# A change to a kernel

A Trainium2 kernel in raw Bass. Each change is traced through the code before it is run; then its result is given, and at the end why.

## The inputs

From the reference program:

~~~python
kernel_name = 'mk_gnn_resnorm_d2_gnn_r8_50bbb3'
~~~

The reference program's inputs, by name, type and shape:

~~~text
x: float32 [1250, 512]
src: int32 [20000]
dst: int32 [20000]
edge_attr_512: float32 [20000, 512]
L0_gnn_gate_W: float32 [512, 4]
L0_gnn_gate_b: float32 [4]
L0_gnn_Wl: float32 [4, 2, 512, 512]
L0_gnn_bl: float32 [4, 2, 512]
L0_gnn_Wr: float32 [4, 2, 512, 512]
L1_gnn_path_coeffs: float32 [64]
L1_gnn_path_indices: int32 [64, 3]
~~~

## The kernel

This version passes the check below. Parts that the changes do not touch are left out, as marked.

~~~python
import concourse.bass as bass
from concourse import mybir
from contextlib import ExitStack
from itertools import count
F32 = mybir.dt.float32
F32R = mybir.dt.float32r
BF16 = mybir.dt.bfloat16
FP16 = mybir.dt.float16
I32 = mybir.dt.int32
ALU = mybir.AluOpType
ACT = mybir.ActivationFunctionType
AX = mybir.AxisListType
P = 128
N = 1250
NT = (N + P - 1) // P
NP = NT * P
LAST = N - (NT - 1) * P
D = 512
KT = D // P
NE = 4
E = 20000
EP = 125
ET = E // EP
EXT, PATHS = 32, 64
BLK = 4
NB = (ET + BLK - 1) // BLK
TAIL = BLK
G = 8
NG = ET // G
PC = 16
NC = PATHS // PC
CW = PC * EXT
SPANS = [(0, 4), (4, 4), (8, 2)]
EPS = 1e-5
RANKS = 2
TR = (NP + 3 * (P - 1)) // P
SLOTS = RANKS * TR
RING = NT // 2
EXACT = 2048.0
ZV = 6
class Chain:
    def __init__(self, eng, sem):
        self.eng, self.sem, self.n = eng, sem, 0
    def __call__(self, ins, running=0):
        self.n += 1
        ins.then_inc(self.sem, 1)
        if self.n > running:
            self.eng.wait_ge(self.sem, self.n - running)
def experts_stage(nc, ctx, dram, keep):
    def sb(name, shape, dt=F32):
        return ctx.enter_context(nc.sbuf_tensor(name, shape, dt))
    def sem(name):
        return ctx.enter_context(nc.semaphore(name))
    with ExitStack() as first:
        XT = first.enter_context(nc.sbuf_tensor("XT", [P, KT, NP], F32))
    RH, RL = sb("RH", [P, RING, D], F32R), sb("RL", [P, RING, D], F32R)
    ring = nc.sbuf_base - 2 * RING * D * 4
    AGX = keep["shared"][:, :].rearrange("p (k n) -> p k n", k=KT)
    with ExitStack() as first:
        def sb1(name, shape, dt=F32):
            return first.enter_context(nc.sbuf_tensor(name, shape, dt))
        X = sb1("X", [P, NT, D])
        HH = sb1("HH", [P, NT, D], F32R)
        HL = sb1("HL", [P, NT, D], F32R)
        AT = sb1("AT", [P, NT, NP])
    ATR = AT[:, :, :].bitcast(F32R)
    H1 = sb("H1", [P, NE, NT, D])
    hidden_rows = nc.sbuf_base - NE * NT * D * 4
    W = sb("W", [P, NE, 2, KT, D])
# ... lines 70 to 73 left out
    with ExitStack() as first:
        INV = first.enter_context(nc.sbuf_tensor("INV", [P, NP], F32))
        AG1 = first.enter_context(nc.sbuf_tensor("AG1", [P, NP], F32))
    INVB = INV[:, :].bitcast(BF16)
    GLT = INV[0:NE, :]
    AROW = sb("AROW", [P, NP], F32R)
    ATS = sb("ATS", [P, NT, P], F32R)
    BB = sb("BB", [P, 2, D])
    BIASED1 = AG1[:, 0:2 * D].rearrange("p (a d) -> p a d", a=2)
    small = keep["shared"][:, :].rearrange("p (n d) -> p n d", d=D)
    AGN, AGT, OWT, BIASED = small[:, 0, :], small[:, 1, :].rearrange("p (k n) -> p k n", k=KT), small[:, 2, :].rearrange("p (k n) -> p k n", k=KT), small[:, 3, :]
    OWN, BASE = small[:, 4:6, :], small[:, 6:8, :]
    GW = sb("GW", [P, KT, NE])
    GB = sb("GB", [P, NE])
    GL = sb("GL", [P, NT, NE])
    RANK = sb("RANK", [P, NT, NE])
    GM = sb("GM", [P, NT])
    GX = sb("GX", [P, NT])
    STATS = sb("STATS", [P, 6])
    MV = sb("MV", [P, 2])
    RSTD = sb("RSTD", [P, 1])
# ... lines 95 to 114 left out
    ROWS = X[:, 0:5, :].rearrange("p t d -> p (t d)").rearrange("p (a n) -> p a n", a=2)
    blocks = sb("blocks", [1, 2, NT], I32)
    CH = sb("CH", [P, RANKS, NE, NT])
    CH16 = sb("CH16", [P, RANKS, NE, NT], BF16)
    SPREAD, PACKED = INVB[:, 0:NT * ET], INV[0:1, NT * ET // 2:]
    spare = AG1[:, 2 * D:]
    PLACE, TOTAL = (spare[:, i * RANKS * NE * NT:(i + 1) * RANKS * NE * NT].rearrange("p (r e t) -> p r e t", r=RANKS, e=NE) for i in range(2))
    RUN = spare[:, 2 * RANKS * NE * NT:2 * RANKS * NE * NT + RANKS * NE * (NT + 1)].rearrange("p (r e t) -> p r e t", r=RANKS, e=NE)
# ... lines 123 to 125 left out
    OFF = sb("OFF", [P, RANKS, NE])
    STEPS = sb("STEPS", [P, TR])
    HROW = sb("HROW", [P, NE])
    PICK = sb("PICK", [P, RANKS, NT, NE])
    WHERE = sb("WHERE", [P, RANKS, NT])
    WHEREI = sb("WHEREI", [P, RANKS, NT], I32)
    NODE = sb("NODE", [P, NT], I32)
    NODEF = sb("NODEF", [P, NT])
    LIST = sb("LIST", [P, SLOTS, 8], I32)
    ENTRY = sb("ENTRY", [P, RANKS, NT, 8], I32)
    SLOT = sb("SLOT", [1, RANKS, TR, NE])
    EXPERT = sb("EXPERT", [1, 2, SLOTS + 1], I32)
# ... lines 138 to 152 left out
    agg_ps, agg_read = sem("agg_ps"), sem("agg_read")
    rows_ps, rows_ready, rows_stored = sem("rows_ps"), sem("rows_ready"), [sem(f"rows_stored{i}") for i in range(2)]
    chosen_ready, places_ps, entries_ready = sem("chosen_ready"), sem("places_ps"), sem("entries_ready")
    list_made, list_cleared, listed, list_loaded = sem("list_made"), sem("list_cleared"), sem("listed"), sem("list_loaded")
    dense_ps, dense_read, h1_ready, h1_stored = sem("dense_ps"), sem("dense_read"), sem("h1_ready"), sem("h1_stored")
    arow_loaded, turned_ps, turned = sem("arow_loaded"), sem("turned_ps"), sem("turned")
    own_loaded, own_ps, own_read, base_loaded = [sem(f"own_loaded{i}") for i in range(2)], sem("own_ps"), sem("own_read"), sem("base_loaded")
    part_high, part_low, part_used = sem("part_high"), sem("part_low"), sem("part_used")
    near_read, nearT_ps, nearT_read = sem("near_read"), sem("nearT_ps"), sem("nearT_read")
    slot_ps, slot_read, row_ready, row_stored = sem("slot_ps"), keep["slot_read"], sem("row_ready"), [sem(f"row_stored{i}") for i in range(2)]
    slot_bias = [sem(f"slot_bias{i}") for i in range(2)]
    var_ready, std_ready, made = sem("var_ready"), sem("std_ready"), sem("made")
    waited_a, waited_v, waited_t = sem("waited_a1"), sem("waited_v1"), sem("waited_t1")
    chain_v, chain_p = sem("chain_v"), sem("chain_p")
    def hidden(e, s):
        return H1[:, bass.ds(e, 1), s, :].rearrange("p a d -> p (a d)")
    def experts_of(eng, regs, j, row=0):
        eng.load(regs, EXPERT[0:1, row, bass.ds(j, len(regs))])
        return [eng.snap(r, min_val=0, max_val=NE - 1) for r in regs]
    def slots(eng, body):
        for rank in range(RANKS):
            body(rank * TR, 0, rank - 1 if rank else None)
            body(rank * TR + 1, 1, rank)
            with eng.Fori(1, TR // 2 - rank) as turn:
                body(rank * TR + turn * 2, 0, rank)
                body(rank * TR + turn * 2 + 1, 1, rank)
        body(SLOTS - 2, 0, RANKS - 1)
        body(SLOTS - 1, 1, RANKS - 1, True)
    def sync_program(sp):
        def weights(e, l):
            for side, name in enumerate(("Wl", "Wr")):
                sp.dma_start(W[:, NE - 1 - e, side, :, :], dram[name][e, l, :, :].rearrange("(k p) o -> p k o", p=P)).then_inc(w_loaded[e], 16)
        def bias(slot, e, l):
            sp.dma_start(BB[:, slot, :], dram["bl"][e, l, :].partition_broadcast(P)).then_inc(bias_loaded[slot], 16)
        sp.dma_start(keep["src"][:, :], dram["srcT"]).then_inc(idx_loaded, 16)
        sp.dma_start(dst, dram["dstT"]).then_inc(idx_loaded, 16)
        sp.dma_start(keep["path"][:, :], dram["paths"].rearrange("(a n) -> a n", a=1)).then_inc(idx_loaded, 16)
        for (t0, nt), loaded in zip(SPANS, x_loaded):
            whole = min(nt, NT - 1 - t0)
# ... lines 192 to 220 left out
        for j in range(SLOTS):
# ... lines 222 to 224 left out
            if j >= TR + 2 and j < TR + 2 + G:
                t = j - TR - 2
                sp.dma_start(keep["x2"][0:EP, t, :], dram["edge_attr"][t * EP:(t + 1) * EP, :]).then_inc(keep["x2_loaded"], 16)
            sp.dma_start(BB[:, j % 2, :], dram["bl"][bass.ds(e, 1), 1, :].rearrange("e d -> (e d)").partition_broadcast(P)).then_inc(slot_bias[j % 2], 16)
        for loaded in slot_bias:
            sp.wait_ge(loaded, 16 * TR)
    def gpsimd_program(pool):
        step = Chain(pool, chain_p)
        nc.gpsimd.memset(X[:, NT - 1, :], 0.0).then_inc(x_zeroed, 1)
        nc.gpsimd.iota(iota32, [[1, NP]], base=0, channel_multiplier=0).then_inc(iota_i, 1)
        nc.gpsimd.memset(ones16[:, :], 1.0)
        nc.gpsimd.memset(zero16[:, :], 0.0)
        nc.gpsimd.memset(before16[:, :], 1.0)
        step(nc.gpsimd.memset(ident[:, :], 0.0))
        nc.gpsimd.affine_select(out=ident[:, :], in_=ident[:, :], compare_op=ALU.not_equal, fill=1.0,
                                base=0, pattern=[[-1, P]], channel_multiplier=1).then_inc(consts, 1)
        nc.gpsimd.affine_select(out=before16[:, :], in_=before16[:, :], compare_op=ALU.is_gt, fill=0.0,
                                base=0, pattern=[[1, P]], channel_multiplier=-1)
        nc.gpsimd.iota(NODE[:, :], [[P, NT]], base=0, channel_multiplier=1)
        step(nc.gpsimd.memset(LIST[:, :, :], 0))
        nc.gpsimd.memset(LIST[:, :, 2:3], NP).then_inc(list_made, 1)
        pool.wait_ge(list_cleared, 16)
        pool.wait_ge(entries_ready, 1)
        for r in range(RANKS):
            for t in range(NT):
                nc.gpsimd.indirect_dma_start(out=dram["list"], out_offset=bass.IndirectOffsetOnAxis(ap=WHEREI[:, r, t:t + 1], axis=0),
                                             in_=ENTRY[:, r, t, :], in_offset=None).then_inc(listed, 16)
        def fetch(out, rows, j, column, loaded):
            nc.gpsimd.indirect_dma_start(out=out, out_offset=None, in_=rows,
                                         in_offset=bass.IndirectOffsetOnAxis(ap=LIST[:, j, column:column + 1], axis=0)).then_inc(loaded, 16)
        def write(j):
            pool.wait_ge(row_ready, j + 1)
            nc.gpsimd.indirect_dma_start(out=dram["once"] if j < TR else dram["x_mid"], out_offset=bass.IndirectOffsetOnAxis(ap=LIST[:, j, 2:3], axis=0),
                                         in_=BASE[:, j % 2, :], in_offset=None).then_inc(row_stored[j % 2], 16)
        def base(j):
            if j > 1:
                pool.wait_ge(row_stored[j % 2], 16 * (j // 2))
            if j == TR:
                pool.wait_ge(row_stored[1], 16 * (TR // 2))
            fetch(BASE[:, j % 2, :], dram["x"] if j < TR else dram["once"], j, 0, base_loaded)
        pool.wait_ge(list_loaded, 16)
        for stored in rows_stored:
            pool.wait_ge(stored, 16 * (NT // 2))
        fetch(AROW[:, :], dram["counts"].bitcast(F32R), 0, 0, arow_loaded)
        pool.wait_ge(h1_stored, 16 * NE * NT)
        for j in range(2):
            fetch(OWN[:, j, :], dram["hidden"], j, 1, own_loaded[j])
        base(0)
        for j in range(SLOTS):
            if j + 1 < SLOTS:
                pool.wait_ge(turned_ps, j + 1)
                fetch(AROW[:, :], dram["counts"].bitcast(F32R), j + 1, 0, arow_loaded)
            if 0 < j < SLOTS - 1:
                pool.wait_ge(own_ps, j)
                fetch(OWN[:, (j + 1) % 2, :], dram["hidden"], j + 1, 1, own_loaded[(j + 1) % 2])
            if j > 0:
                write(j - 1)
                base(j)
            if j == 1:
                nc.gpsimd.memset(keep["zrow16"][:, :], 0.0).then_inc(keep["zeroed"], 1)
            if 1 < j < NT + 2:
                w = j - 2
                step(nc.gpsimd.iota(keep["numbers"][:, :], [[1, P]], base=w * P, channel_multiplier=0))
                step(nc.gpsimd.tensor_copy(keep["iota_w"][:, w * P:(w + 1) * P], keep["numbers"][:, :]))
        pool.sem_inc(keep["iota_ready"], 1)
        write(SLOTS - 1)
        for stored in row_stored:
            pool.wait_ge(stored, 16 * TR)
    def scalar_program(act):
        n = 0
        for t0, nt in SPANS:
            for k in range(KT):
# ... lines 297 to 308 left out
        with act.Fori(0, NT // 2) as turn:
            for half in range(2):
                w = turn * 2 + half
                act.wait_ge(window_ps, w + 1)
                nc.scalar.copy(degf[:, bass.ds(w * P, P)], ps[:, half * 4 + 2, 2 * P:3 * P]).then_inc(degrees_read, 1)
                for b, (t0, nt) in enumerate(SPANS):
                    last = nc.scalar.copy(AT[:, t0:t0 + nt, bass.ds(w * P, P)], ps[:, half * 4 + b, 0:nt * P].rearrange("p (t n) -> p t n", n=P))
                last.then_inc(window_read, 1)
        def counts_rows(w):
            act.wait_ge(rows_ps, w + 1)
            if w > 1:
                act.wait_ge(rows_stored[w % 2], 16 * (w // 2))
            for b, (t0, nt) in enumerate(SPANS):
                last = nc.scalar.copy(ROWS[:, w % 2, t0 * P:(t0 + nt) * P], ps[:, b, 0:nt * P])
            last.then_inc(rows_ready, 1)
# ... lines 324 to 335 left out
        regs = [act.alloc_register(f"expert_a{i}") for i in range(2)]
        def high(j, e, s):
            if s >= RING:
                act.wait_ge(part_used, j * NT + s - RING + 1)
            act.sem_inc(waited_a, 1)
            nc.scalar.copy(RH[:, s % RING, :], hidden(e, s)).then_inc(part_high, 1)
        def high_of_next(j, e, s):
            act.wait_ge(part_used, j * NT + RING + s + 1)
            act.sem_inc(waited_a, 1)
            nc.scalar.copy(RH[:, s, :], hidden(e, s)).then_inc(part_high, 1)
        def turned_rows(j):
            act.wait_ge(turned_ps, j + 1)
            act.sem_inc(waited_a, 1)
            for b, (t0, nt) in enumerate(SPANS):
                last = nc.scalar.copy(ATS[:, t0:t0 + nt, :], ps[:, 5 + b, 0:nt * P].rearrange("p (t n) -> p t n", n=P))
            last.then_inc(turned, 1)
        def own_rows(j):
            act.wait_ge(own_ps, j + 1)
            act.sem_inc(waited_a, 1)
            nc.scalar.copy(OWT, ps[:, 4, :].rearrange("p (k n) -> p k n", n=P)).then_inc(own_read, 1)
        act.wait_ge(entries_ready, 1)
        act.sem_inc(waited_a, 1)
# ... lines 358 to 363 left out
        def slot(j, half, before, last=False):
# ... lines 365 to 382 left out
        def root(j):
            act.wait_ge(var_ready, j - TR + 1)
            act.sem_inc(waited_a, 1)
            nc.scalar.activation(RSTD[:, :], RSTD[:, :], ACT.Sqrt).then_inc(std_ready, 1)
        slots(act, slot)
        root(SLOTS - 1)
    def vector_program(dve):
        step = Chain(dve, chain_v)
        dve.wait_ge(idx_loaded, 48)
        nc.vector.tensor_copy(srcF[:, 0:ET], keep["src"][:, :])
        nc.vector.memset(srcF[:, ET:], 0.0)
        nc.vector.memset(keep["dstF"][:, ET:], -1.0)
        nc.vector.tensor_scalar(keep["path"][:, :], keep["path"][:, :], EXT, None, ALU.mult)
# ... lines 396 to 436 left out
        def groups_windows():
            row = INV[0:1, :]
            gp3 = row[:, 0:NT * NG].rearrange("p (w g) -> p w g", w=NT)
            step(nc.vector.tensor_reduce(gp3, keep["present"][:, :, :].rearrange("p w (g k) -> p w g k", k=G), AX.X, ALU.max))
            step(nc.vector.tensor_scalar(row[:, 500:500 + NT], STEPS[0:1, 0:NT], 1.0 / P, None, ALU.mult))
            first_and_end(gp3.rearrange("p w g -> p g w"), NT, NG, keep["windows"][:, :, 0], keep["windows"][:, :, 1], row[:, 500:500 + NT], row[:, 520:520 + NT], row[:, 540:540 + NG], row[:, 560:560 + NG], row[:, 600:600 + NT * NG])
        for i in range(len(SPANS)):
            dve.wait_ge(x_loaded[i], 32 if i == len(SPANS) - 1 else 16)
        dve.wait_ge(high_ready, 1)
        def logits():
            dve.wait_ge(gate_loaded, 48)
            dve.wait_ge(gate_ps, 1)
            step(nc.vector.tensor_tensor(GL[:, :, :], ps[:, 7, 0:NT * NE].rearrange("p (t e) -> p t e", e=NE), GB[:, :].unsqueeze(1).broadcast_to([P, NT, NE]), ALU.add))
            dve.sem_inc(logits_read, 1)
# ... lines 451 to 521 left out
        def flags():
            for j in range(G):
                last = nc.vector.memset(weight[:, j:j + 1], float(2 ** j))
            step(last)
            step(nc.vector.tensor_tensor(spread, keep["present"][:, :, :].rearrange("p w (g k) -> p w g k", k=G), weight.unsqueeze(1).unsqueeze(1).broadcast_to([1, NT, NG, G]), ALU.mult))
            step(nc.vector.tensor_reduce(packed, spread, AX.X, ALU.add))
            step(nc.vector.memset(keep["bits"], 0))
            step(nc.vector.tensor_copy(keep["bits"][:, :, 0:NT].rearrange("p g w -> p w g"), packed))
            dve.sem_inc(keep["bits_ready"], 1)
            step(nc.vector.tensor_scalar(keep["dstF"][:, :], keep["dstF"][:, :], -1.0, None, ALU.mult))
            dve.sem_inc(keep["negated"], 1)
# ... lines 533 to 535 left out
        with dve.Fori(0, NT) as w:
            lo = dve.value_load(blocks[0:1, 0, bass.ds(w, 1)], min_val=0, max_val=ET - 1)
            steps = dve.value_load(blocks[0:1, 1, bass.ds(w, 1)], min_val=1, max_val=NB)
            with dve.Fori(0, steps) as b:
# ... lines 540 to 543 left out
                for j in range(BLK):
                    dve.wait_ge(oh_free, at * BLK + j + 1)
                    nc.vector.tensor_scalar(ohs[0:EP, j, :], iota16[0:EP, :], srcF[:, bass.ds(first + j, 1)], None, ALU.is_equal)
                    nc.vector.tensor_scalar(ohd[0:EP, j, :], iota16[0:EP, bass.ds(w * P, P)], keep["dstF"][:, bass.ds(first + j, 1)], None, ALU.is_equal).then_inc(oh_ready, 1)
                dve.reg_add(done, done, 1)
            nc.vector.tensor_tensor(HL[:, bass.ds(w, 1), :], X[:, bass.ds(w, 1), :], HH[:, bass.ds(w, 1), :].bitcast(F32), ALU.subtract).then_inc(low_ready, 1)
        step(nc.vector.tensor_copy(keep["present"][:, :, :], cnt))
        dve.wait_ge(degrees_read, NT - 1)
# ... lines 552 to 582 left out
        regs = [dve.alloc_register(f"expert_v{i}") for i in range(2)]
        def low(j, e, s):
            dve.wait_ge(part_high, j * NT + s + 1)
            dve.sem_inc(waited_v, 1)
            nc.vector.tensor_tensor(RL[:, s % RING, :], hidden(e, s), RH[:, s % RING, :].bitcast(F32), ALU.subtract).then_inc(part_low, 1)
        def finish(rank, j, half):
# ... lines 589 to 591 left out
            def made_by(n):
                dve.wait_ge(made, at + n)
                dve.sem_inc(waited_v, 1)
            def biased():
                dve.wait_ge(slot_ps, j + 1)
                dve.sem_inc(waited_v, 1)
                dve.wait_ge(slot_bias[half], 8 * (j - half) + 16)
                dve.sem_inc(waited_v, 1)
                nc.vector.tensor_tensor(BIASED, ps[:, half, :], BB[:, half, :], ALU.add).then_inc(made, 1)
            def above():
                made_by(1)
                dve.sem_inc(slot_read, 1)
                nc.vector.tensor_scalar(BIASED, BIASED, 0.0, None, ALU.max).then_inc(made, 1)
            def added():
                made_by(2)
                dve.wait_ge(base_loaded, 16 * (j + 1))
                dve.sem_inc(waited_v, 1)
                nc.vector.scalar_tensor_tensor(row, BIASED, mine[:, 3:4].bitcast(F32), row, ALU.mult, ALU.add).then_inc(row_ready if rank == 0 else made, 1)
            def spread():
                made_by(3)
                nc.vector.bn_stats(STATS[:, :], row).then_inc(made, 1)
            def mean():
                made_by(4)
                nc.vector.bn_aggr(MV[:, :], STATS[:, :]).then_inc(made, 1)
            def variance():
                made_by(5)
                nc.vector.tensor_scalar(RSTD[:, :], MV[:, 1:2], EPS, None, ALU.add).then_inc(var_ready, 1)
            def inverse():
                dve.wait_ge(std_ready, j - TR + 1)
                dve.sem_inc(waited_v, 1)
                nc.vector.reciprocal(RSTD[:, :], RSTD[:, :]).then_inc(made, 1)
            def normalized():
                made_by(6)
                nc.vector.tensor_scalar(row, row, MV[:, 0:1], RSTD[:, 0:1], ALU.subtract, ALU.mult).then_inc(row_ready, 1)
# ... lines 626 to 629 left out
        def slot(j, half, before, last=False):
# ... lines 631 to 640 left out
            if before is not None:
                dve.wait_ge(nearT_ps, j)
                dve.sem_inc(waited_v, 1)
            nc.vector.tensor_scalar(AGN, ps[:, 2, :], LIST[:, bass.ds(j, 1), :].rearrange("p a c -> p (a c)")[:, 4:5].bitcast(F32), None, ALU.mult).then_inc(near_read, 1)
            for s in range(RING):
                if norms:
# ... lines 647 to 653 left out
    def tensor_program(pe):
# ... lines 655 to 660 left out
        for i, (t0, nt) in enumerate(SPANS):
            pe.wait_ge(x_loaded[i], 32 if i == len(SPANS) - 1 else 16)
            for k in range(KT):
                if n >= 2:
# ... lines 665 to 679 left out
        def window(w, half):
# ... lines 681 to 684 left out
            with pe.Fori(0, steps) as blk:
                at = pe.snap(done, min_val=0, max_val=NT * NB)
                for j in range(BLK):
                    pe.wait_ge(oh_ready, at * BLK + j + 1)
                    for s in range(NT):
                        nc.tensor.matmul(ps[:, half * 4 + s // 4, (s % 4) * P:(s % 4 + 1) * P], ohs[0:EP, j, s * P:(s + 1) * P], ohd[0:EP, j, :], start=False, stop=False, skip_group_check=True)
                    nc.tensor.matmul(ps[:, half * 4 + 2, 2 * P:3 * P], ones16[0:EP, :], ohd[0:EP, j, :], start=False, stop=False, skip_group_check=True).then_inc(oh_free, 1)
                pe.reg_add(done, done, 1)
            for b, width in enumerate((4 * P, 4 * P, 3 * P)):
# ... lines 694 to 706 left out
        def sum_rows(k, bank, t0, nt, counts, dt):
            for s in range(NT):
                for part in (HH, HL):
                    mm = nc.tensor.matmul(ps[:, bank, 0:nt * P], part[:, s, k * P:(k + 1) * P].bitcast(dt), counts[:, s, t0 * P:(t0 + nt) * P], start=(s == 0 and part is HH), stop=(s == NT - 1 and part is HL))
            mm.then_inc(agg_ps, 1)
        def aggregate(t0, nt, n, k):
            if n >= 4:
                pe.wait_ge(agg_read, n - 3)
            elif n == 3:
                pe.wait_ge(logits_read, 1)
            with pe.If(beyond < 1):
                sum_rows(k, 4 + n % 4, t0, nt, ATR, F32R)
            with pe.If(beyond > 0):
                sum_rows(k, 4 + n % 4, t0, nt, AT, F32)
        def turn_counts(w):
            def blocks_of(counts, one):
                for s in range(NT):
                    mm = nc.tensor.matmul(ps[:, s // 4, s % 4 * P:(s % 4 + 1) * P], counts[:, s, w * P:(w + 1) * P], one, start=True, stop=True)
                mm.then_inc(rows_ps, 1)
            if w > 0:
                pe.wait_ge(rows_ready, w)
            with pe.If(beyond < 1):
                blocks_of(ATR, identr[:, :])
            with pe.If(beyond > 0):
                blocks_of(AT, ident[:, :])
# ... lines 732 to 761 left out
        regs = [pe.alloc_register(f"expert_t{i}") for i in range(1)]
        def turn_row(j):
            def blocks_of(counts, one):
                for s in range(NT):
                    mm = nc.tensor.matmul(ps[:, 5 + s // 4, s % 4 * P:(s % 4 + 1) * P], counts[:, s * P:(s + 1) * P], one, start=True, stop=True)
                mm.then_inc(turned_ps, 1)
            pe.wait_ge(arow_loaded, 16 * (j + 1))
            pe.sem_inc(waited_t, 1)
            with pe.If(beyond < 1):
                blocks_of(AROW, identr[:, :])
            with pe.If(beyond > 0):
                blocks_of(AROW[:, :].bitcast(F32), ident[:, :])
        def turn_own(j, half):
            pe.wait_ge(own_loaded[half], 8 * (j - half) + 16)
            pe.sem_inc(waited_t, 1)
            for k in range(KT):
                mm = nc.tensor.transpose(ps[:, 4, k * P:(k + 1) * P], OWN[:, half, k * P:(k + 1) * P], ident[:, :])
            mm.then_inc(own_ps, 1)
        def near(j, tiles):
            def rows_of(dt):
                for s in tiles:
                    pe.wait_ge(part_low, j * NT + s + 1)
                    pe.sem_inc(waited_t, 1)
                    for part in (RH, RL):
                        mm = nc.tensor.matmul(ps[:, 2, :], ATS[:, s, :].bitcast(dt), part[:, s % RING, :].bitcast(dt), start=(s == 0 and part is RH), stop=(s == NT - 1 and part is RL))
                    mm.then_inc(part_used, 1)
            with pe.If(beyond < 1):
                rows_of(F32R)
            with pe.If(beyond > 0):
                rows_of(F32)
        def slot(j, half, before, last=False):
            e, = experts_of(pe, regs, j, 1)
            bank = ps[:, half, :]
            def product(side, k):
                own = (AGT, OWT)[side]
                weights = W[:, bass.ds(e, 1), side, k, :].rearrange("p a d -> p (a d)")
                return nc.tensor.matmul(bank, own[:, k, :], weights, start=(side == 1 and k == 0), stop=(side == 0 and k == KT - 1))
            def first_half():
                if isinstance(j, int) and j == TR:
                    pe.wait_ge(w_loaded[NE - 1], 64)
                pe.wait_ge(own_read, j + 1)
                pe.sem_inc(waited_t, 1)
                if not isinstance(j, int) or j > 1:
                    pe.wait_ge(slot_read, j - 1)
                    pe.sem_inc(waited_t, 1)
                for k in range(KT // 2):
                    product(1, k)
# ... lines 809 to 840 left out
def messages_stage(nc, ctx, dram, keep):
    def sem(name):
        return ctx.enter_context(nc.semaphore(name))
    def at(name, shape, dt, offset):
        return nc.alloc_sbuf_tensor_at(name, shape, dt, offset=offset)
    ring, hidden, weights, behind = keep["places"]
    KB16 = G * D * 4
    S = at("S", [P, 2, 2, G, P], F32, ring)
    SQ = at("SQ", [P, G // 2, P], BF16, ring + KB16)
    IDX = at("IDX", [P, 2, G], I32, ring + KB16 + G // 2 * P * 2)
    SUM = at("SUM", [P, NT, PATHS * EXT], F32, hidden)
    PR = [at("PR0", [P, G, CW], F32, weights), at("PR1", [P, G, CW], F32, behind)]
    X1 = [at("X10", [P, G, D], F32, weights + 2 * KB16), at("X11", [P, G, D], F32, weights + KB16)]
    X2 = [keep["x2"], keep["shared"][:, 0:G * D].rearrange("p (g d) -> p g d", d=D)]
    ROW = at("ROW", [P, NT, D], F32, weights + 2 * KB16)
# ... lines 856 to 859 left out
    STATS = sq.bitcast(F32)[:, 0:6 * NT].rearrange("p (t s) -> p t s", s=6)
    MV = sq.bitcast(F32)[:, 6 * NT:8 * NT].rearrange("p (t s) -> p t s", s=2)
    RSTD, SHIFT = (sq.bitcast(F32)[:, i * NT:(i + 1) * NT] for i in (8, 9))
    HALVES = (range(0, NT // 2), range(NT // 2, NT))
    LATE = NT - 2
    def out_tiles(t0, n):
        return PR[t0 // G][:, t0 % G:t0 % G + n, :]
    ps = keep["ps"]
    x2_loaded = [keep["x2_loaded"], sem("x2_loaded1")]
    x1_loaded = [sem(f"x1_loaded{i}") for i in range(2)]
    idx_ready, waited_p, waited_v, waited_a, waited_t = (sem(name) for name in ("idx_ready", "waited_p", "waited_v", "waited_a", "waited_t"))
    zeroed, first_zeroed, sum_zeroed = keep["zeroed"], sem("first_zeroed"), sem("sum_zeroed")
    iota_ready, negated, bits_ready = keep["iota_ready"], keep["negated"], keep["bits_ready"]
    products_ready = sem("products_ready")
    head_loaded, head_ready = sem("head_loaded"), sem("head_ready")
    seeded, chunk_done, stored, cleared = sem("seeded"), sem("chunk_done"), sem("stored"), sem("cleared")
    squares, squares_read, first_ready = sem("squares"), sem("squares_read"), sem("first_ready")
    extra_ready, extra_ps, extra_stored = sem("extra_ready"), sem("extra_ps"), sem("extra_stored")
    res_loaded, out_stored = sem("res_loaded"), sem("out_stored")
    scaled = sem("scaled")
    summed, spread_done, means_done = ([sem(f"{name}{i}") for i in range(2)] for name in ("summed", "spread_done", "means_done"))
    var_ready, std_ready, rstd_done, scales_ready = (sem(name) for name in ("var_readyb", "std_readyb", "rstd_done", "scales_ready"))
    out_first, out_middle, out_late = sem("out_first"), sem("out_middle"), sem("out_late")
    PAIRS = NT * NG * NC
    first_bank, other_bank = ps[:, 0:NC, :], ps[:, NC:2 * NC, :]
    def windows_of(eng, regs, g):
        eng.load(regs, keep["windows"][0:1, bass.ds(g, 1), :].rearrange("p a k -> p (a k)"))
    def bounds(eng, regs):
        return eng.snap(regs[0], min_val=0, max_val=NT - 1), eng.snap(regs[1], min_val=1, max_val=NT)
    def groups(eng, body):
        with eng.Fori(0, NG // 2) as turn:
            for half in range(2):
                body(turn * 2 + half, half, turn)
    def sync_program(sp):
        def load(g, half):
            sp.wait_ge(products_ready, (g + 1) * NC)
            sp.dma_start(X2[half][0:EP, :, :], dram["edge_attr"][bass.ds(g * (G * EP), G * EP), :].rearrange("(g p) d -> p g d", p=EP)).then_inc(x2_loaded[half], 16)
        sp.wait_ge(x1_loaded[0], 16 * (G // 2))
        load(1, 1)
        with sp.Fori(1, NG // 2) as turn:
            for half in range(2):
                load(turn * 2 + half, half)
        sp.wait_ge(products_ready, (NG + 1) * NC)
        sp.dma_start(ROW[:, :, :], dram["x_mid"][0:NP, :].rearrange("(t p) d -> p t d", p=P)).then_inc(res_loaded, 16)
        def store(t0, nt, ready, n):
            sp.wait_ge(ready, n)
            sp.dma_start(dram["out"][t0 * P:(t0 + nt) * P, :].rearrange("(t p) d -> p t d", p=P), out_tiles(t0, nt)).then_inc(out_stored, 16)
# ... lines 907 to 910 left out
    def gpsimd_program(pool):
        def gather(g, half):
            pool.wait_ge(products_ready, (g + 1) * NC)
            nc.gpsimd.tensor_copy(IDX[0:EP, half, :], keep["src"][:, bass.ds(g * G, G)]).then_inc(idx_ready, 1)
            pool.wait_ge(idx_ready, g)
            pool.sem_inc(waited_p, 1)
            for j in range(G):
                nc.gpsimd.indirect_dma_start(out=X1[half][0:EP, j, :], out_offset=None, in_=dram["x_mid"],
                                             in_offset=bass.IndirectOffsetOnAxis(ap=IDX[0:EP, half, j:j + 1], axis=0)).then_inc(x1_loaded[half], 16)
        for j in [*range(G // 2, G), *range(G // 2)]:
            nc.gpsimd.indirect_dma_start(out=X1[0][0:EP, j, :], out_offset=None, in_=dram["x_mid"],
                                         in_offset=bass.IndirectOffsetOnAxis(ap=keep["src"][0:EP, j:j + 1], axis=0)).then_inc(head_loaded if j >= G // 2 else x1_loaded[0], 16)
        gather(1, 1)
        with pool.Fori(1, NG // 2) as turn:
            for half in range(2):
                gather(turn * 2 + half, half)
    def vector_program(dve):
        dve.sem_inc(chunk_done, 2)
# ... lines 929 to 932 left out
        def load_paths(c):
            regs = [dve.alloc_register(f"path_off{next(made)}") for _ in range(2 * PC)]
            dve.load(regs, keep["path"][0:1, c * 2 * PC:(c + 1) * 2 * PC])
            return [dve.snap(r, True, min_val=0, max_val=D - EXT) for r in regs]
        paths, made = [None], count()
        def multiply(c, half, off, tiles, between=None):
            for j in range(PC):
                ins = nc.vector.tensor_tensor(PR[c % 2][0:EP, tiles, j * EXT:(j + 1) * EXT], X1[half][0:EP, tiles, bass.ds(off[j], EXT)], X2[half][0:EP, tiles, bass.ds(off[PC + j], EXT)], ALU.mult)
                if between:
                    ins.then_inc(products_ready, 1) if j == PC - 1 else None
                    between(j)
            return ins
        off = load_paths(0)
        dve.wait_ge(head_loaded, 16 * (G // 2))
        dve.wait_ge(x2_loaded[0], 16 * G)
        multiply(0, 0, off, slice(G // 2, G)).then_inc(head_ready, 1)
        dve.wait_ge(x1_loaded[0], 16 * (G // 2))
        multiply(0, 0, off, slice(0, G // 2)).then_inc(products_ready, 1)
        def products(g, half, turn, between=None):
            for c in range(NC):
                off = paths[0]
                def chunk():
                    if between and c == NC - 1:
                        between(-1)
                    dve.wait_ge(chunk_done, g * NC + c + 1)
                    dve.sem_inc(waited_v, 1)
                    if c == 0:
                        dve.wait_ge(x1_loaded[half], turn * (16 * G) + 16 * (G if half else G // 2))
                        dve.wait_ge(x2_loaded[half], turn * 16 + (16 if half else 16 * G))
                    if between and c == NC - 1:
                        multiply(c, half, off, slice(0, G), between)
                    else:
                        multiply(c, half, off, slice(0, G)).then_inc(products_ready, 1)
                if (half, c) == (0, 0) and not isinstance(turn, int):
                    with dve.If(turn > 0):
                        off = load_paths(0)
                        chunk()
                        dve.sem_inc(waited_v, 1)
                elif (half, c) == (0, 0):
                    off = load_paths(0)
                    chunk()
                else:
                    chunk()
                if (half, c) != (1, NC - 1):
                    paths[0] = load_paths((c + 1) % NC)
        with dve.Fori(0, NG // 2 - 1) as turn:
            for half in range(2):
# ... lines 980 to 982 left out
        LEAD = EARLY + PC // 2
        def load_segs(n):
            regs = [dve.alloc_register(f"seg_off{n + i}") for i in range(4)]
            dve.load(regs, keep["path"][0:1, 2 * PATHS + n:2 * PATHS + n + 4])
            segs[n:n + 4] = [dve.snap(r, True, min_val=0, max_val=D - EXT) for r in regs]
        def add(i, n):
            rows = slice(HALVES[i].start, HALVES[i].stop)
            if n > 0:
                dve.wait_ge(summed[i], n)
            dve.wait_ge(scaled, n + 1)
            seg = ROW[:, rows, bass.ds(segs[n], EXT)]
            nc.vector.tensor_tensor(seg, SUM[:, rows, n * EXT:(n + 1) * EXT], seg, ALU.add).then_inc(summed[i], 1)
        def first_rows(j):
            if j < 0:
                dve.wait_ge(res_loaded, 16)
                for n in range(EARLY):
                    add(0, n)
                load_segs(8)
            elif j % 2:
                add(0, EARLY + j // 2)
            if j == PC - 4:
                load_segs(12)
# ... lines 1005 to 1013 left out
        def spread(i, t):
            if t == HALVES[i].start:
                dve.wait_ge(summed[i], PATHS)
            nc.vector.bn_stats(STATS[:, t, :], ROW[:, t, :]).then_inc(spread_done[i], 1)
        def mean(i, t):
            dve.wait_ge(spread_done[i], t - HALVES[i].start + 1)
            nc.vector.bn_aggr(MV[:, t, :], STATS[:, t, :]).then_inc(means_done[i], 1)
        def variance(i, here):
            dve.wait_ge(means_done[i], NT // 2)
            nc.vector.tensor_scalar(RSTD[:, here], MV[:, here, 1], EPS, None, ALU.add).then_inc(var_ready, 1)
        def inverse(i, here):
            dve.wait_ge(std_ready, i + 1)
            nc.vector.reciprocal(RSTD[:, here], RSTD[:, here]).then_inc(rstd_done, 1)
        def shift(i, here):
            dve.wait_ge(rstd_done, i + 1)
            nc.vector.scalar_tensor_tensor(SHIFT[:, here], MV[:, here, 0], -1.0, RSTD[:, here], ALU.mult, ALU.mult).then_inc(scales_ready, 1)
        def normalize(i):
            tiles = HALVES[i]
            here = slice(tiles.start, tiles.stop)
            for t in tiles:
                yield spread(i, t)
            for t in tiles:
                yield mean(i, t)
            yield variance(i, here)
            yield inverse(i, here)
            yield shift(i, here)
# ... lines 1040 to 1044 left out
        for _ in normalize(1):
# ... lines 1046 to 1048 left out
    def scalar_program(act):
        made, extras, ahead_g, other = (act.alloc_register(name) for name in ("made_a", "extras_a", "ahead_g", "other_a"))
# ... lines 1051 to 1054 left out
        def second_of(span):
            act.reg_add(other, span[0], 1)
            return act.snap(other, min_val=1, max_val=NT - 1)
# ... lines 1058 to 1071 left out
        def group_onehots(g, slot):
            lo, hi = bounds(act, span[slot])
            with act.If(hi - lo > 1):
                with act.If(hi - lo < 3):
                    onehot(g, second_of(span[slot]), slot, 1)
                act.reg_add(made, made, 0)
            onehot(g, lo, slot, 0)
            act.sem_inc(first_ready, 1)
# ... lines 1080 to 1089 left out
        def columns(w, c):
            return SUM[:, bass.ds(w, 1), c * CW:(c + 1) * CW].rearrange("p a n -> p (a n)")
        def store(k, c, slot):
            lo, hi = bounds(act, span[slot])
            act.wait_ge(chunk_done, k + 3)
            act.sem_inc(waited_a, 1)
            with act.If(hi - lo > 1):
                with act.If(hi - lo < 3):
                    nc.scalar.copy(columns(second_of(span[slot]), c), other_bank[:, c, :])
                act.reg_add(made, made, 0)
            nc.scalar.copy(columns(lo, c), first_bank[:, c, :]).then_inc(stored, 1)
            act.wait_ge(stored, k + 1)
            act.sem_inc(waited_a, 1)
        def seed(c, slot):
            lo, hi = bounds(act, span[slot])
            with act.If(hi - lo > 1):
                with act.If(hi - lo < 3):
                    nc.scalar.copy(other_bank[:, c, :], columns(second_of(span[slot]), c))
                act.reg_add(made, made, 0)
            nc.scalar.copy(first_bank[:, c, :], columns(lo, c)).then_inc(seeded, 1)
# ... lines 1110 to 1123 left out
        def factors(c):
            for n in range(c * PC, (c + 1) * PC):
                columns_of = SUM[:, :, n * EXT:(n + 1) * EXT]
                nc.scalar.activation(columns_of, columns_of, ACT.Identity, scale=keep["coef"][:, n:n + 1]).then_inc(scaled, 1)
# ... lines 1128 to 1166 left out
        for half in range(2):
# ... lines 1168 to 1170 left out
        for i, tiles in enumerate((HALVES[0], range(LATE, NT))):
# ... lines 1172 to 1175 left out
            for t in tiles:
                nc.scalar.activation(out_tiles(t, 1)[:, 0, :], ROW[:, t, :], ACT.Identity, bias=SHIFT[:, t:t + 1], scale=RSTD[:, t:t + 1]).then_inc(out_late if i else out_first, 1)
        act.wait_ge(out_late, 2)
        nc.scalar.dma_start(dram["out"][(NT - 1) * P:N, :], out_tiles(NT - 1, 1)[0:LAST, 0, :]).then_inc(out_stored, 16)
    def tensor_program(pe):
# ... lines 1181 to 1185 left out
        other = pe.alloc_register("here_w")
        pe.reg_mov(extras, 0)
        def flags_of(g, half):
            lo, hi = bounds(pe, span[half])
            pe.load(flags[half], bits[0:1, bass.ds(g, 1), bass.ds(lo, 2)].rearrange("p a k -> p (a k)"))
        def window(g, c, bank, half, which, flags):
            late = half == 0 and c == 0
            here = pe.snap(flags, min_val=0, max_val=2 ** G - 1)
            for tiles in (range(G // 2, G), range(G // 2 - 1, -1, -1)):
                if late and 0 in tiles:
                    pe.wait_ge(products_ready, (g + 2) * NC + c + 1)
                    pe.sem_inc(waited_t, 1)
                with pe.If(here % 2 ** (G // 2) > 0 if 0 in tiles else here >= 2 ** (G // 2)):
# ... lines 1199 to 1203 left out
        def sums(g, half, turn):
            lo, hi = bounds(pe, span[half])
            for c in range(NC):
                pe.wait_ge(first_ready, g + 1)
                pe.wait_ge(seeded, g * NC + c + 1)
                if half == 0 and c == 0:
                    pe.wait_ge(head_ready, 1)
                    with pe.If(turn > 0):
                        pe.wait_ge(products_ready, (g + 2) * NC + c + 1)
                        pe.sem_inc(waited_t, 1)
                else:
                    pe.wait_ge(products_ready, (g + 2) * NC + c + 1)
                    pe.sem_inc(waited_t, 1)
                with pe.If(hi - lo > 1):
                    with pe.If(hi - lo < 3):
                        window(g, c, other_bank[:, c, :], half, 1, flags[half][1])
                    with pe.If(hi - lo > 2):
                        with pe.Fori(lo + 1, hi) as w:
                            pe.load([other], bits[0:1, bass.ds(g, 1), bass.ds(w, 1)].rearrange("p a k -> p (a k)"))
                            pe.wait_ge(extra_ready, pe.snap(extras, min_val=0, max_val=PAIRS) + 1)
                            pe.sem_inc(waited_t, 1)
                            window(g, c, other_bank[:, c, :], half, 1, other).then_inc(extra_ps, 1)
# ... lines 1226 to 1250 left out
def gnn_kernel(nc, x, srcT, dstT, edge_attr, gate_W, gate_b, Wl, bl, Wr, coeffs, paths, out):
    ctx = ExitStack()
    with ctx:
        x_mid = nc.dram_tensor("x_mid", (NP + 1, D), F32, kind="Internal").ap()
        once = nc.dram_tensor("once", (NP + 1, D), F32, kind="Internal").ap()
        counts = nc.dram_tensor("counts", (NP, NP), F32, kind="Internal").ap()
        hidden = nc.dram_tensor("hidden", (NE * NP, D), F32, kind="Internal").ap()
        lists = nc.dram_tensor("lists", (SLOTS * P, 8), I32, kind="Internal").ap()
        dram = dict(x=x, srcT=srcT, dstT=dstT, edge_attr=edge_attr, gate_W=gate_W, gate_b=gate_b,
                    Wl=Wl, bl=bl, Wr=Wr, coeffs=coeffs, paths=paths, out=out, x_mid=x_mid,
                    once=once, counts=counts, hidden=hidden, list=lists)
        keep = {}
        for name, shape, dt in (("src", [EP, ET], I32),
# ... lines 1264 to 1266 left out
            keep[name] = ctx.enter_context(nc.sbuf_tensor(name + "_kept", shape, dt))
        keep["shared"] = ctx.enter_context(nc.sbuf_tensor("shared_kept", [P, KT * NP], F32))
# ... lines 1269 to 1273 left out
        keep["ps"] = ctx.enter_context(nc.psum_tensor("ps", [P, 8, D], F32))
        for name in ("x2_loaded", "zeroed", "iota_ready", "negated", "bits_ready", "slot_read"):
            keep[name] = ctx.enter_context(nc.semaphore(name + "_kept"))
# ... lines 1277 to 1280 left out
        def _(sp):
            first[0](sp)
            second[0](sp)
        @block.gpsimd
        def _(pool):
            first[1](pool)
            second[1](pool)
        @block.scalar
        def _(act):
            first[2](act)
            second[2](act)
        @block.vector
        def _(dve):
            first[3](dve)
            second[3](dve)
        @block.tensor
        def _(pe):
            first[4](pe)
            second[4](pe)
def kernel(x, src, dst, edge_attr_512, L0_gnn_gate_W, L0_gnn_gate_b, L0_gnn_Wl, L0_gnn_bl, L0_gnn_Wr,
# ... lines 1301 to 1305 left out
    paths = np.asarray(L1_gnn_path_indices)
# ... lines 1307 to 1317 left out
    args = [nc.dram_tensor(f"in_{k}", a.shape, mybir.dt.from_np(a.dtype), kind="ExternalInput").ap() for k, a in arrays.items()]
    out = nc.dram_tensor("out_dram", (N, D), F32, kind="ExternalOutput").ap()
# ... lines 1320 to 1323 left out
~~~

## The check

Each version is built for the chip and then run in the instruction-level simulator with its race detector on. The run must end, and the outputs must be finite and agree with the reference within bounds. A version can fail by a data race, a semaphore race, a deadlock, NaN or inf, wrong values, a read of memory that it has not written, or a refusal by the build. The simulator fills memory that was never written with NaN and refuses most reads of bytes that still belong to an earlier tile.

## Change 1, to the kernel above

~~~diff
--- before.py
+++ after.py
@@ -156,7 +156,7 @@
     list_made, list_cleared, listed, list_loaded = sem("list_made"), sem("list_cleared"), sem("listed"), sem("list_loaded")
     dense_ps, dense_read, h1_ready, h1_stored = sem("dense_ps"), sem("dense_read"), sem("h1_ready"), sem("h1_stored")
     arow_loaded, turned_ps, turned = sem("arow_loaded"), sem("turned_ps"), sem("turned")
-    own_loaded, own_ps, own_read, base_loaded = [sem(f"own_loaded{i}") for i in range(2)], sem("own_ps"), sem("own_read"), sem("base_loaded")
+    own_loaded, own_ps, own_read, base_loaded = [sem(f"own_loaded{i}") for i in range(2)], sem("own_ps"), sem("own_read"), [sem(f"base_loaded{i}") for i in range(2)]
     part_high, part_low, part_used = sem("part_high"), sem("part_low"), sem("part_used")
     near_read, nearT_ps, nearT_read = sem("near_read"), sem("nearT_ps"), sem("nearT_read")
     slot_ps, slot_read, row_ready, row_stored = sem("slot_ps"), keep["slot_read"], sem("row_ready"), [sem(f"row_stored{i}") for i in range(2)]
@@ -261,7 +261,7 @@
                 pool.wait_ge(row_stored[j % 2], 16 * (j // 2))
             if j == TR:
                 pool.wait_ge(row_stored[1], 16 * (TR // 2))
-            fetch(BASE[:, j % 2, :], dram["x"] if j < TR else dram["once"], j, 0, base_loaded)
+            fetch(BASE[:, j % 2, :], dram["x"] if j < TR else dram["once"], j, 0, base_loaded[j % 2])
         pool.wait_ge(list_loaded, 16)
         for stored in rows_stored:
             pool.wait_ge(stored, 16 * (NT // 2))
@@ -277,9 +277,13 @@
             if 0 < j < SLOTS - 1:
                 pool.wait_ge(own_ps, j)
                 fetch(OWN[:, (j + 1) % 2, :], dram["hidden"], j + 1, 1, own_loaded[(j + 1) % 2])
-            if j > 0:
+            if j == TR:
+                pool.wait_ge(row_stored[0], 16 * (TR // 2))
                 write(j - 1)
                 base(j)
+            elif j > 0:
+                base(j)
+                write(j - 1)
             if j == 1:
                 nc.gpsimd.memset(keep["zrow16"][:, :], 0.0).then_inc(keep["zeroed"], 1)
             if 1 < j < NT + 2:
@@ -604,7 +608,7 @@
                 nc.vector.tensor_scalar(BIASED, BIASED, 0.0, None, ALU.max).then_inc(made, 1)
             def added():
                 made_by(2)
-                dve.wait_ge(base_loaded, 16 * (j + 1))
+                dve.wait_ge(base_loaded[half], 8 * (j - half) + 16)
                 dve.sem_inc(waited_v, 1)
                 nc.vector.scalar_tensor_tensor(row, BIASED, mine[:, 3:4].bitcast(F32), row, ALU.mult, ALU.add).then_inc(row_ready if rank == 0 else made, 1)
             def spread():
@@ -871,7 +875,7 @@
     zeroed, first_zeroed, sum_zeroed = keep["zeroed"], sem("first_zeroed"), sem("sum_zeroed")
     iota_ready, negated, bits_ready = keep["iota_ready"], keep["negated"], keep["bits_ready"]
     products_ready = sem("products_ready")
-    head_loaded, head_ready = sem("head_loaded"), sem("head_ready")
+    head_loaded, middle_loaded, head_ready = sem("head_loaded"), sem("middle_loaded"), sem("head_ready")
     seeded, chunk_done, stored, cleared = sem("seeded"), sem("chunk_done"), sem("stored"), sem("cleared")
     squares, squares_read, first_ready = sem("squares"), sem("squares_read"), sem("first_ready")
     extra_ready, extra_ps, extra_stored = sem("extra_ready"), sem("extra_ps"), sem("extra_stored")
@@ -894,7 +898,7 @@
         def load(g, half):
             sp.wait_ge(products_ready, (g + 1) * NC)
             sp.dma_start(X2[half][0:EP, :, :], dram["edge_attr"][bass.ds(g * (G * EP), G * EP), :].rearrange("(g p) d -> p g d", p=EP)).then_inc(x2_loaded[half], 16)
-        sp.wait_ge(x1_loaded[0], 16 * (G // 2))
+        sp.wait_ge(x1_loaded[0], 16 * (G // 4))
         load(1, 1)
         with sp.Fori(1, NG // 2) as turn:
             for half in range(2):
@@ -917,9 +921,9 @@
             for j in range(G):
                 nc.gpsimd.indirect_dma_start(out=X1[half][0:EP, j, :], out_offset=None, in_=dram["x_mid"],
                                              in_offset=bass.IndirectOffsetOnAxis(ap=IDX[0:EP, half, j:j + 1], axis=0)).then_inc(x1_loaded[half], 16)
-        for j in [*range(G // 2, G), *range(G // 2)]:
+        for j in [*range(G // 2, G), *range(G // 4, G // 2), *range(G // 4)]:
             nc.gpsimd.indirect_dma_start(out=X1[0][0:EP, j, :], out_offset=None, in_=dram["x_mid"],
-                                         in_offset=bass.IndirectOffsetOnAxis(ap=keep["src"][0:EP, j:j + 1], axis=0)).then_inc(head_loaded if j >= G // 2 else x1_loaded[0], 16)
+                                         in_offset=bass.IndirectOffsetOnAxis(ap=keep["src"][0:EP, j:j + 1], axis=0)).then_inc(head_loaded if j >= G // 2 else middle_loaded if j >= G // 4 else x1_loaded[0], 16)
         gather(1, 1)
         with pool.Fori(1, NG // 2) as turn:
             for half in range(2):
@@ -946,8 +950,18 @@
         dve.wait_ge(head_loaded, 16 * (G // 2))
         dve.wait_ge(x2_loaded[0], 16 * G)
         multiply(0, 0, off, slice(G // 2, G)).then_inc(head_ready, 1)
-        dve.wait_ge(x1_loaded[0], 16 * (G // 2))
-        multiply(0, 0, off, slice(0, G // 2)).then_inc(products_ready, 1)
+        next_rows = [dve.alloc_register(f"next_off{j}") for j in range(PC)]
+        def load_next_rows():
+            dve.load(next_rows, keep["path"][0:1, 2 * PC:3 * PC])
+        def load_next_paths():
+            regs = [dve.alloc_register(f"path_off{next(made)}") for _ in range(PC)]
+            dve.load(regs, keep["path"][0:1, 3 * PC:4 * PC])
+            return [dve.snap(r, True, min_val=0, max_val=D - EXT) for r in next_rows + regs]
+        load_next_rows()
+        dve.wait_ge(middle_loaded, 16 * (G // 4))
+        multiply(0, 0, off, slice(G // 4, G // 2))
+        dve.wait_ge(x1_loaded[0], 16 * (G // 4))
+        multiply(0, 0, off, slice(0, G // 4)).then_inc(products_ready, 1)
         def products(g, half, turn, between=None):
             for c in range(NC):
                 off = paths[0]
@@ -957,7 +971,7 @@
                     dve.wait_ge(chunk_done, g * NC + c + 1)
                     dve.sem_inc(waited_v, 1)
                     if c == 0:
-                        dve.wait_ge(x1_loaded[half], turn * (16 * G) + 16 * (G if half else G // 2))
+                        dve.wait_ge(x1_loaded[half], turn * (16 * G) + 16 * (G if half else G // 4))
                         dve.wait_ge(x2_loaded[half], turn * 16 + (16 if half else 16 * G))
                     if between and c == NC - 1:
                         multiply(c, half, off, slice(0, G), between)
@@ -967,7 +981,10 @@
                     with dve.If(turn > 0):
                         off = load_paths(0)
                         chunk()
+                        load_next_rows()
                         dve.sem_inc(waited_v, 1)
+                    paths[0] = load_next_paths()
+                    continue
                 elif (half, c) == (0, 0):
                     off = load_paths(0)
                     chunk()
~~~

### Trace

1. Hunks in order.
 - `base_loaded` becomes two semaphores.
 - `base(j)` increments `base_loaded[j % 2]`.
 - The pool loop issues `base(j)` before `write(j - 1)`, except at j == TR, which gets one more wait on `row_stored[0]`.
 - `added()` waits on `base_loaded[half]` for `8 * (j - half) + 16`.
 - `middle_loaded` is new.
 - The sync wait on `x1_loaded[0]` drops from `16 * (G // 2)` to `16 * (G // 4)`.
 - The first gathers run in order 4-7, 2-3, 0-1 on three semaphores.
 - The vector engine gets 16 registers `next_rows`, `load_next_rows` and `load_next_paths`, and splits the tiles 0-3 multiply in two.
 - The c == 0 wait of `products` uses `G // 4`.
 - The symbolic (0, 0) branch reloads `next_rows`, takes `paths[0] = load_next_paths()` and continues.

2. Constants: NT = 10, TR = 1661 // 128 = 12, SLOTS = 24, RING = 5, G = 8, NG = 20, NC = 4, PC = 16.

3. Pool order in the first trips. Before the loop `base(0)` fills BASE slot 0. At j = 1, `base(1)` has no wait and fills slot 1, then `write(0)` waits for `row_ready` 1. Is slot 1 free that early? BASE is `small[:, 6:8, :]` inside `shared`, which AGX also covers. The pool has passed `pool.wait_ge(h1_stored, 16 * NE * NT)`, after which it already fills OWN and BASE slot 0 in the same storage. Nothing printed for slot 0 of the list uses `small[:, 7, :]`; AGN, AGT, OWT, BIASED and OWN are at 0 to 5. The early fetch is covered by that wait.

4. A middle trip, j = 5: `base(5)` waits `row_stored[1]` >= 32, which writes 1 and 3 give; `write(3)` was issued at j = 4. BASE slot 1 is therefore no longer read by its store when it is refilled. `write(4)` follows. In general `base(j)` needs `write(j - 2)`, issued one trip earlier, so the new order waits for nothing issued after it. Last trip, j = 23: `row_stored[1]` >= 176 needs writes 1, 3, ..., 21, eleven of them, the last issued at j = 22. Then come `write(22)` and, after the loop, `write(23)`. Both counters end at 192 = `16 * TR`.

5. The rank switch. Does a read of `once` overtake a write of it? At j = 12, `row_stored[0]` >= 96 asks for writes 0, 2, ..., 10, all issued. `write(11)` then goes out, and `base(12)` waits for `row_stored[1]` >= 96, that is writes 1, 3, ..., 11. All twelve stores to `once` have landed before the first fetch from it. At j = 13, `base(13)` reads `once` ahead of `write(12)`, but `write(12)` stores to `x_mid`. No overlap there.

6. Stores may share the spare row NP. With the new order `write(j - 1)` follows `base(j)`, which has waited for `write(j - 2)`; at j = 12 the added wait does that job, and at j = 13 `row_stored[1]` >= 96 does. The stores are more ordered than before inside the loop. `write(23)` can still overlap `write(22)`, a pair whose ordering the hunk leaves as it was.

7. Two base fetches can now be in flight together. The Trainium skill's page on DMA warns that two DMAs sharing a semaphore can fill each other's counts. The split answers this: thresholds are 16, 16, 32, 32 for j = 0 to 3, and 192 for j = 22 and 23. Each semaphore has one fetch outstanding, because `base(j + 2)` waits for the store of row j, which follows `added()`. `biased()` uses the same expression with the same `j` and `half`, so the argument types fit. Part of `finish` is left out and no claim rests on it.

8. Sync side. `x1_loaded[0]` gets 2 × 16 = 32 from tiles 0 and 1, matching `16 * (G // 4)`. Could `load(1, 1)` overwrite `shared` too soon? The gathers are issued after `pool.wait_ge(stored, 16 * TR)` on both halves, so the store of the last BASE row is complete before any of them. That also places the last list slot's computation before it. Closed by that wait.

9. Vector counts. `head_loaded` 64 covers tiles 4-7, `middle_loaded` 32 tiles 2-3, `x1_loaded[0]` 32 tiles 0-1. For half 0 the later threshold is turn × 128 + 32: turn 1 gives 160 after `gather(2, 0)`, and turn 9 gives 1184 = 32 + 9 × 128. Half 1 is unchanged. Chunk c = 1 of group 0 reads all eight tiles of X1[0], after all three waits on the same engine.

10. The multiply of tiles 2-3 has no increment. Who orders its PR[0] bytes for the tensor engine? The tiles 0-1 multiply comes later on the vector queue and its last instruction increments `products_ready`. The skill's PSUM page states strict FIFO for VectorE, so the increment, attached to an engine instruction, follows the unmarked ones. `window` waits for `products_ready` 9 at g = 0, c = 0 before the low tiles; the initial value is presumably set in lines left out. The low-tile increment stays single, so the count is unaltered.

11. Path offsets. `load_paths(1)` would read entries 32 to 63. `next_rows` reads 32 to 47 and `load_next_paths` reads 48 to 63, concatenated in that order, so `off[j]` and `off[PC + j]` are right. At turn 0 the If is skipped and `next_rows` holds the load made before the loop. At turns 1 to 8 it is reloaded after `chunk()` inside the If. The snap follows the If, so both routes give it a loaded register. `continue` skips only the ordinary `load_paths(1)`. An integer turn takes the `elif`, which does not use `next_rows`.

12. Registers. Does a donated `next_rows` break on the second trip? The body is traced once, and the load stands ahead of the snap in every later trip, so a reused register is refilled. Pressure: 32 offsets plus 16 live ones, 48 and a few loop registers. The Trainium skill does not state a register limit; nothing printed shows an overflow. Two semaphores are added against the 256 on the core, of which some are reserved, and the printed lists stay below that.

13. Forecast. The riskiest new access is the fetch into BASE ahead of the previous row's store. It is closed by `pool.wait_ge(row_stored[j % 2], 16 * (j // 2))` together with the split `base_loaded`. No count fails in the first, middle or last trips, and the rank switch is explicitly waited for. What remains is the unproved register room on the vector engine. A pass is expected.

Verdict before the run: it passes the check (chance of passing: 84 in 100).

### Result

The version failed with a data race.

~~~text
RaceCondition: Single-core race (core 0)
WRITE(x_mid) without proper synchronization with prior op WRITE(x_mid) that updates row_stored0 to 192, but this WRITE only waited on row_stored0 >= 176. Both are SDMA packets (numbered per (queue, engine) ring, over the whole run, in the order their producers registered them): prior is packet #114 on SWDGE queue 0 (qPoolDynamic) engine 15; current is packets on SWDGE queue 0 (qPoolDynamic) engines 0,1,2,3,4,5,6,7,8,9,10,11,12,13,14,15 (#115 on engine 0): one is a single packet on engine 15 and the other is sprayed over several engines, of which that one is not known to move, alone, the bytes  [cut]
Prior Instruction I-1160 :  PL DMACopy out=[dt.float32@x_mid_set:[[512, 1281], [1, 512]]] in=[dt.float32@shared_kept_set+3072:[[5120, 128], [1, 512]], dt.int32@LIST_set+178:[[192, 128], [1, 1]], R[Pool_last_index_1158]] queue=qPoolDynamic mode=Copy oob_is_err=True cce_op=AluOpType.bypass single_packet=False ant_dge_precooked=False  update:S[row_stored0]+=16
Current Instruction I-1165 :  PL DMACopy out=[dt.float32@x_mid_set:[[512, 1281], [1, 512]]] in=[dt.float32@shared_kept_set+3584:[[5120, 128], [1, 512]], dt.int32@LIST_set+186:[[192, 128], [1, 1]], R[Pool_last_index_1163]] queue=qPoolDynamic mode=Copy oob_is_err=True cce_op=AluOpType.bypass single_packet=False ant_dge_precooked=False  update:S[row_stored1]+=16
~~~

## Trying a fix

The prior store updates `row_stored0` to 192: it is `write(22)`. The current one updates `row_stored1`: `write(23)`. The 176 comes from `base(22)`, which counts writes 0 to 20. Both can store to spare row NP of `x_mid`. Step 6 names the pair but calls its ordering unchanged. Formerly `write(22)` preceded `base(23)`; by the Trainium skill's page on DMA, that fetch's increments land after earlier writes of each engine, and `added()` required them before `row_ready` 24. The `elif` body's `base(j)` before `write(j - 1)` removes this cover. Earlier stores are covered by the next `base` or the TR wait; only the one after the loop has neither. It has to wait for `row_stored[0]` at 192, which keeps the early fetch. The message is cut after "the bytes".

~~~diff
--- before.py
+++ after.py
@@ -292,4 +292,5 @@
                 step(nc.gpsimd.tensor_copy(keep["iota_w"][:, w * P:(w + 1) * P], keep["numbers"][:, :]))
         pool.sem_inc(keep["iota_ready"], 1)
+        pool.wait_ge(row_stored[0], 16 * TR)
         write(SLOTS - 1)
         for stored in row_stored:
~~~

Twelve even rows give `row_stored[0]` exactly 192, the last by `write(22)`, which is issued before the new wait and needs nothing after it, so no deadlock arises. Inside the loop every store already has its predecessor awaited, the rank switch included. No later increment reaches that semaphore. The remaining risk is in the messages stage, whose split gathers and carried path registers may hide a second fault; their counts agree on paper, so a pass is likely. Chance of passing: 88 in 100.

The patched version passed the check.

The run confirms that waiting for `row_stored[0]` at 192 closes the race; the patched version was not run on a chip. The patch cures the fault. It gives up only the overlap of the last two stores and keeps `base(23)` ahead of `write(22)`. That both stores can hit spare row NP is likely rather than shown: `LIST` is preset to NP, but lines that fill and load the list are left out. The message gives each store's destination as all 1281 rows of `x_mid`, so it does not name the row either. The 176 on `row_stored[0]` counts only the even writes 0, 2, ..., 20. No hunk was tested alone, and the check reports no other fault in the patched version.

## Why change 1 failed

Within one ring a write after an earlier write is not ordered, and nothing is ordered across engines; the Trainium skill's page on DMA makes the full semaphore count the ordering. Before the change the count of `base_loaded` at 16 × 24 = 384 carried it.

Chip harm is unclear: if only spare row NP repeats, no printed read would see it, but the code filling ENTRY is left out.

The trace in hindsight. Step 6 went wrong. It named the exact pair and then closed it with "a pair whose ordering the hunk leaves as it was", without looking for what ordered the pair before.

Its "more ordered than before" is also false: the old chain through `base_loaded`, `added()` and `row_ready` already ordered neighbouring stores. The wait added at `j == TR`, for `write(10)` before `write(11)`, showed that the swap needed a replacement where the loop's pattern breaks. The end of the loop is the other such place, and the patched version puts the same kind of wait there.

Step 13 built its forecast on that. The waits it relied on have the right counts, but none made `write(23)` wait for `write(22)`. It named the fetch into BASE as the riskiest access when the race was between two stores. The register room that it left as the open doubt did not stop the patched version.

To carry over. When a change moves a fetch ahead of a store on one SWDGE queue, check whether that fetch's completion was what proved the store had landed, and recheck the last store after the loop, where no next fetch's wait replaces it.
